# A change to a kernel

A Trainium2 kernel in raw Bass. Each change is traced through the code before it is run; then its result is given, and at the end why.

## The inputs

From the reference program:

~~~python
kernel_name = 'mk_conv_seq_d4_conv_nhwc96_r2_2deded'
~~~

The reference program's inputs, by name, type and shape:

~~~text
x: float32 [8, 64, 64, 48]
L0_conv_w_qkv: float32 [48, 144]
L0_conv_b_qkv: float32 [144]
L0_conv_w_ln: float32 [48, 48]
L0_conv_b_ln: float32 [48]
L0_conv_bn_gamma: float32 [48]
L0_conv_bn_beta: float32 [48]
L0_conv_bn_mean: float32 [48]
L0_conv_bn_var: float32 [48]
L0_conv_w1: float32 [1, 1, 96, 96]
L0_conv_b1: float32 [96]
L0_conv_w2: float32 [3, 3, 96, 96]
L0_conv_b2: float32 [96]
L0_conv_w3: float32 [1, 1, 96, 48]
L0_conv_b3: float32 [48]
L1_conv_dw_kernel: float32 [3, 3, 1, 48]
L1_conv_dw_bias: float32 [48]
L1_conv_pw_kernel: float32 [1, 1, 48, 48]
L1_conv_pw_bias: float32 [48]
L1_conv_gamma: float32 [48]
L1_conv_beta: float32 [48]
L1_conv_moving_mean: float32 [48]
L1_conv_moving_var: float32 [48]
L2_conv_Wr: float32 [48, 4]
L2_conv_br: float32 [4]
L2_conv_Wpw: float32 [4, 48, 192]
L2_conv_bpw: float32 [4, 192]
L2_conv_Wdw: float32 [4, 3, 3, 192]
L2_conv_bdw: float32 [4, 192]
L2_conv_Wpwl: float32 [4, 192, 48]
L2_conv_bpwl: float32 [4, 48]
L2_conv_g1: float32 [192]
L2_conv_b1: float32 [192]
L2_conv_m1: float32 [192]
L2_conv_v1: float32 [192]
L2_conv_g2: float32 [192]
L2_conv_b2: float32 [192]
L2_conv_m2: float32 [192]
L2_conv_v2: float32 [192]
L2_conv_g3: float32 [48]
L2_conv_b3: float32 [48]
L2_conv_m3: float32 [48]
L2_conv_v3: float32 [48]
L3_conv_dw_kernel: float32 [3, 3, 1, 48]
L3_conv_dw_bias: float32 [48]
L3_conv_pw_kernel: float32 [1, 1, 48, 48]
L3_conv_pw_bias: float32 [48]
L3_conv_gamma: float32 [48]
L3_conv_beta: float32 [48]
L3_conv_moving_mean: float32 [48]
L3_conv_moving_var: float32 [48]
~~~

## The kernel

This version passes the check below. Parts that the changes do not touch are left out, as marked.

~~~python
from contextlib import ExitStack
import concourse.bass as bass
from concourse import mybir
F32 = mybir.dt.float32
F32R = mybir.dt.float32r
ALU = mybir.AluOpType
ACT = mybir.ActivationFunctionType
AX = mybir.AxisListType
IMAGES, H, W, C = 8, 64, 64, 48
C2 = 2 * C
TOKENS = H * W
PAIRS = H // 2
HALF = TOKENS // 2
STEP = 2
RUN = PAIRS // STEP
EXPERTS = 4
# ... lines 17 to 21 left out
BANK = 512
CHUNKS = TOKENS // BANK
PCHUNKS = HALF // BANK
ROWS = BANK // W
Q_AT, X_AT, ONE_AT, K_AT, TOK = 0, C, 2 * C, 2 * C + 1, 3 * C + 1
ODD_AT = 64
P2 = ODD_AT + C
SUMS = 2 * C + 1
BN_EPS = 1e-3
SLOPE = 0.2
L0, L1, L3, L2 = 0, 1, 2, 3
# ... lines 33 to 52 left out
    def __init__(self, banks, readers, first_free=False):
        assert len(readers) % 2 == 0
        self.banks, self.readers, self.first_free = banks, readers, first_free
    def bank(self, k):
        return self.banks[k % 2]
    def take(self, pe, image, k):
        sem, each, nth = self.readers[k - 2]
# ... lines 60 to 64 left out
class Chain:
    def __init__(self, sem, each):
        self.sem, self.each = sem, each
    def begin(self, engine, image):
        self.engine, self.image, self.k = engine, image, 0
    def __call__(self, instruction):
        instruction.then_inc(self.sem, 1)
        self.k += 1
        self.engine.wait_ge(self.sem, self.image * self.each + self.k)
    def end(self):
        assert self.k == self.each, self.k
# ... lines 76 to 80 left out
def conv_chain_kernel(nc, a, out):
    ctx = ExitStack()
    with ctx:
        def sb(name, shape, dt=F32):
            return ctx.enter_context(nc.sbuf_tensor(name, shape, dt))
        def sem(name):
            return ctx.enter_context(nc.semaphore(name))
# ... lines 88 to 92 left out
        ones = sb("ones", [128, 128])
# ... lines 94 to 102 left out
        wva_aug = sb("wva_aug", [SUMS, C2])
# ... lines 104 to 108 left out
        wt_h, wt_l = ({n: sb(f"wt_{part}{n}", [128, 5, P2], F32R) for n in (L1, L3)} for part in "hl")
        conv_bias = sb("conv_bias", [P2, 2])
        wpw = sb("wpw", [C2, EXPERTS, M])
        wr, br = sb("wr", [P2, EXPERTS]), sb("br", [128, EXPERTS])
        wpl = sb("wpl", [128, EXPERTS, 2, C])
        lin, lin_const = sb("lin", [128, Y_ALL, EXPERTS]), sb("lin_const", [128, Y_ALL])
        s1, s2, u, r = (sb(n, [128, k, 2 * RUN]) for n, k in (("s1", 2), ("s2", 1), ("u", 2), ("r", 1)))
        twin = sb("twin", [P2, C])
        gt, gm = sb("gt", [SUMS, C]), sb("gm", [SUMS, C])
        rk = sb("rk", [C, 1])
        msum, mean = sb("msum", [P2, PCHUNKS]), sb("mean", [P2, 1])
        rwz, rw = sb("rwz", [128, EXPERTS]), sb("rw", [128, EXPERTS])
        dyn = sb("dyn", [128, Y_ALL])
        routed = sb("routed", [P2, M])
        wk, mean_b, gs = routed[0:C2, :], routed[:, 0:128], routed[:, 0:SUMS]
        ew_h, ew_l = (sb(n, [C2, E_ALL], F32R) for n in ("ew_h", "ew_l"))
        mixed = sb("mixed", [128, 2 * C])
        pk = mixed[:, :].rearrange("p (c f) -> p c f", c=2)
        prod = mixed[:, 0:Y_ALL * EXPERTS].rearrange("p (y e) -> p y e", e=EXPERTS)
        pc = sb("pc", [128, 3, C])
        with nc.sbuf_tensor("y1_low", [128, (H + 2) * WP], F32R) as y1_low:
            y1_l = y1_low[0:C2, :].rearrange("p (h w) -> p h w", w=WP)
        tok = sb("tok", [128, RUN, 2, TOK])
        xcm = sb("xcm", [P2 + 1, RUN * 128])
        xq = sb("xq", [C2 + 1, 2, BANK])
        y1_buffers = sb("y1", [P2, Y1_BUFFERS, BANK])
        y1, x2_m = y1_buffers[0:C2, :, :], y1_buffers[:, 0:2, :]
        y1_parts = sb("y1_parts", [128, 2, H + 2, WP], F32R)
        y1_h, y1_h_again = (y1_parts[0:C2, part, :, :] for part in range(2))
        y2 = [t[0:C2, 0:2, :].rearrange("p a n -> p (a n)") for t in (xq, y1)]
        v = sb("v", [P2, 2, BANK])
        a_parts = {n: sb(f"a_parts{n}", [128, 2, PAIRS + 2, WP], F32R) for n in (L1, L3)}
        a_h, a_l = ({n: a_parts[n][0:P2, part, :, :] for n in (L1, L3)} for part in range(2))
        b_parts = y1_parts[:, :, 1:PAIRS + 1, :]
        x2 = [sb(f"x2_{name}", [C2, PAIRS, WP], F32R) for name in ("even", "odd")]
        x2_h, x2_l = (y1_parts[0:P2, part, PAIRS + 1:H + 1, 1:W + 1] for part in range(2))
# ... lines 145 to 154 left out
        def scratch(partitions, width):
            at = scratch_used[0]
# ... lines 157 to 172 left out
        banks = [ctx.enter_context(nc.psum_tensor(f"bank{n}", [128, BANK], F32)) for n in range(8)]
# ... lines 174 to 179 left out
        xt_done, qk_done, g_done, m2_done, xqt_done = (sem(n) for n in ("xt_done", "qk_done", "g_done", "m2_done", "xqt_done"))
        conv1_done, conv2_done, w3_done, l1_done = (sem(n) for n in ("conv1_done", "conv2_done", "w3_done", "l1_done"))
        rw_done, expand_done, project_done, l3_done, outt_done = (sem(n) for n in ("rw_done", "expand_done", "project_done", "l3_done", "outt_done"))
        xcm_ready, squared, q4_ready, root_q, root_k = (sem(n) for n in ("xcm_ready", "squared", "q4_ready", "root_q", "root_k"))
        norm_q, norm_k = sem("norm_q"), sem("norm_k")
        u_ready, q_scaled, k_scaled = sem("u_ready"), sem("q_scaled"), sem("k_scaled")
        gs_ready, gt_done = sem("gs_ready"), sem("gt_done")
# ... lines 187 to 190 left out
        b_copied = {n: [sem(f"b{n}_copied{m}") for m in range(PCHUNKS)] for n in (L1, L3)}
        x2_ready, x2h_ready, x2l_ready, x2_copied = (sem(n) for n in ("x2_ready", "x2h_ready", "x2l_ready", "x2_copied"))
        mean_ready, rwz_ready, rw_ready = (sem(n) for n in ("mean_ready", "rwz_ready", "rw_ready"))
        tap1_ready, edge_cleared, y1l_edges = sem("tap1_ready"), sem("edge_cleared"), sem("y1l_edges")
        apart_copied, shifts_copied = ([sem(f"{n}_copied{p}") for p in range(PIECES)] for n in ("apart", "shifts"))
        diag_ready, taps_done = sem("diag_ready"), sem("taps_done")
        h1b_ready, h1a_ready, h2_ready = (sem(n) for n in ("h1b_ready", "h1a_ready", "h2_ready"))
# ... lines 198 to 204 stand in the diff
        tap_step, x2_read = sem("tap_step"), sem("x2_read")
        A_XT, A_QK, A_G, A_M2, A_XQ = 0, 4, 12, 13, 14
        ring_a = Ring(banks[0:2], [(xcm_ready, 4, n + 1) for n in range(4)]
                      + [(squared, 16, 2 * n + 2) for n in range(8)]
                      + [(gt_ready, 2, 2), (w1_ready, 1, 1)]
                      + [(xq_ready, CHUNKS, n + 1) for n in range(CHUNKS)])
        B_W3, B_L1, B_RW, B_HALO, B_E = 0, (4, 5, 6, 7), 8, 9, 10
        ring_b = Ring(banks[2:4], [(v_ready, PCHUNKS, n + 1) for n in range(PCHUNKS)]
                      + [(x2_ready, PCHUNKS, n + 1) for n in range(PCHUNKS)]
                      + [(rwz_ready, 1, 1), (h1b_ready, 6, 2)]
                      + [(h1b_ready, 6, n + 3) for n in range(4)] + [(h1a_ready, 8, n + 1) for n in range(8)])
# ... lines 216 to 225 stand in the diff
        def in_turn(*units):
            return [(n, t) for t in range(TAPS) for n in units if t > 0 or n < OTHER_UNITS]
        def one_ahead(first, second, order):
            taps = {first: iter(range(1, TAPS)), second: iter(range(1, TAPS))}
            return [(n, next(taps[n])) for n in order]
        STEPS = in_turn(0, 2) + in_turn(1, 3) + one_ahead(4, 5, (4, 4, 5, 4, 4, 5, 4, 5, 4, 5, 4, 5, 4, 5, 5, 5))
# ... lines 232 to 238 stand in the diff
                r0 = n * UNIT_ROWS
                return h1b, dwb[:, r0:r0 + UNIT_ROWS, :], 1, r0
# ... lines 241 to 253 left out
        def last_value(n, t):
            return TAP_STEPS * LAST + LAST_STEPS.index((n, t)) + 1
        LAST = IMAGES - 1
# ... lines 257 to 265 left out
        def outc_of(image):
            return xcm[0:P2, :] if image is LAST - 1 else outc
# ... lines 268 to 328 left out
        def tokens(at, outer=()):
            return columns(tok[:, :, :, :], at, [*outer, [TOK, 2 * RUN], [1, C]])
        def token(par, i, at, n):
            return tok[:, i, par, at:at + n]
        def after(engine, semaphore, value):
            if not isinstance(value, int) or value > 0:
                engine.wait_ge(semaphore, value)
# ... lines 336 to 341 left out
        def _(dve):
            for n, tile in enumerate(cleared_tiles):
                nc.vector.memset(tile[:], 0.0).then_inc(cleared, 1)
            steps = [0]
            def step(instruction, name=None):
                instruction.then_inc(prep_dve, 1)
                steps[0] += 1
                dve.wait_ge(prep_dve, steps[0])
# ... lines 350 to 444 left out
            def prepare_experts():
# ... lines 446 to 449 left out
                step(nc.vector.tensor_tensor(pick[:, ODD_AT:P2], ident[0:C2, 0:C], ident[0:C2, C:C2], ALU.add))
                dve.wait_ge(prep_pe, 15)
                step(nc.vector.tensor_tensor(wpw[:, :, :], wpw[:, :, :], columns(banks[7][0:C2, :], 192, [[0, EXPERTS], [1, M]]), ALU.mult))
                step(nc.vector.tensor_tensor(wpl[:, :, :, :].rearrange("p e c f -> p (e c) f"),
                                             wpl[:, :, :, :].rearrange("p e c f -> p (e c) f"),
                                             columns(banks[7][:, :], 128, [[0, 2 * EXPERTS], [1, C]]), ALU.mult))
# ... lines 456 to 458 left out
                for c in range(2):
                    w_in = colm[:, c, U_WDW:U_ROWS].rearrange("p (e t) -> p t e", e=EXPERTS)
                    step(nc.vector.tensor_scalar(lin[:, Y_DW + c * TAPS:Y_DW + (c + 1) * TAPS, :], w_in,
                                                 invm[:, c, 1:2], None, ALU.mult))
                    step(nc.vector.tensor_scalar(lin[:, Y_DWB + c, :], colm[:, c, U_BDW:U_BDW + EXPERTS], invm[:, c, 1:2], None, ALU.mult))
                    step(nc.vector.tensor_scalar(lin[:, Y_B1 + c, :], colm[:, c, U_BPW:U_BPW + EXPERTS], invm[:, c, 0:1], None, ALU.mult))
                    step(nc.vector.tensor_copy(lin_const[:, Y_DWB + c:Y_DWB + c + 1], shiftm[:, c, 1:2]))
                    step(nc.vector.tensor_copy(lin_const[:, Y_B1 + c:Y_B1 + c + 1], shiftm[:, c, 0:1]))
                step(nc.vector.tensor_scalar(lin[0:P2, Y_B3, :], col96[:, T_BPWL:T_BPWL + EXPERTS], inv96[:, L2:L2 + 1], None, ALU.mult))
                step(nc.vector.tensor_copy(lin_const[0:P2, Y_B3:Y_B3 + 1], shift96[:, L2:L2 + 1]))
                step(nc.vector.memset(h1a[:, 0:H + 2:H + 1, :], 0.0))
                step(nc.vector.memset(h1a[:, :, 0:WP:WP - 1], 0.0))
# ... lines 471 to 482 stand in the diff
                nc.vector.tensor_scalar_max(s2[:, 0, :], s2[:, 0, :], 1e-12).then_inc(norm_q, 1)
                attn_chain.end()
            def norms_end(image):
                attn2_chain.begin(dve, image)
                dve.wait_ge(root_q, image + 1)
                attn2_chain(nc.vector.reciprocal(r[:, 0, :], s2[:, 0, :]))
                attn2_chain(nc.vector.tensor_tensor(r[:, 0, :], r[:, 0, :], u[:, 0, :], ALU.mult))
                q = tokens(Q_AT)
                nc.vector.tensor_tensor(q, q, columns(r[:, :, :], 0, [[1, 2 * RUN], [0, C]]), ALU.mult).then_inc(q_scaled, 1)
                attn2_chain.end()
            def sums_apart(image):
                bank = ring_a.bank(A_G)
                dve.wait_ge(g_done, 2 * image + 2)
                for at in (0, ODD_AT):
                    nc.vector.tensor_copy(gs[at:at + C, :], bank[at:at + C, 0:SUMS]).then_inc(gs_ready, 1)
            def sums_out(image):
                bank = ring_a.bank(A_G)
                both_parities = bank[0:SUMS, 128:128 + C]
                dve.wait_ge(gt_done, image + 1)
                nc.vector.tensor_copy(gt[:, :], both_parities).then_inc(gt_ready, 1)
                nc.vector.tensor_tensor(gm[:, :], both_parities, gram_mask[:, :], ALU.mult).then_inc(gt_ready, 1)
# ... lines 504 to 507 left out
            def conv1_weights(image):
                bank = ring_a.bank(A_M2)
                dve.wait_ge(root_k, image + 1)
                nc.vector.reciprocal(rk[:, :], rk[:, :]).then_inc(rk_ready, 1)
                dve.wait_ge(rk_ready, image + 1)
                nc.vector.tensor_scalar(w1_cur[0:C, :], bank[0:C, 0:C2], rk[:, 0:1], None, ALU.mult).then_inc(w1_ready, 1)
            def depthwise_at(image, place, steps=slice(None)):
                if image is not None:
                    done = sum(steps_at[:place])
                    chosen = range(done, done + steps_at[place])[steps]
                    depthwise(image, chosen.start, chosen.stop)
            def depthwise(image, s0, s1):
                for s in range(s0, s1):
# ... lines 521 to 528 left out
                    if t == 0:
                        nc.vector.tensor_scalar(dst, tap_input(n, 0), weight, dyn[:, Y_DWB + c:Y_DWB + c + 1],
                                                ALU.mult, ALU.add).then_inc(tap_step, 1)
                    else:
                        if (n, t - 1) in STEPS:
                            dve.wait_ge(tap_step, step_value(image, n, t - 1))
                        nc.vector.scalar_tensor_tensor(out=dst, in0=tap_input(n, t), scalar=weight,
                                                       in1=dst, op0=ALU.mult, op1=ALU.add).then_inc(tap_step, 1)
            def depthwise_last(chosen):
                for n, t in LAST_STEPS[chosen]:
                    taps, dst, c = last_unit(n)
                    weight = dyn_last[:, Y_DW + c * TAPS + t:Y_DW + c * TAPS + t + 1]
                    if t == 1 and n >= OTHER_UNITS:
                        dve.wait_ge(tap1_ready, (UNITS - 2) * LAST + n - 2)
                    if t == 0:
                        nc.vector.tensor_scalar(dst, taps[0], weight, dyn_last[:, Y_DWB + c:Y_DWB + c + 1],
                                                ALU.mult, ALU.add).then_inc(tap_step, 1)
                    else:
                        if (n, t - 1) in LAST_STEPS:
                            dve.wait_ge(tap_step, last_value(n, t - 1))
                        nc.vector.scalar_tensor_tensor(out=dst, in0=taps[t], scalar=weight,
                                                       in1=dst, op0=ALU.mult, op1=ALU.add).then_inc(tap_step, 1)
            def halo_out(f):
                bank = ring_b.bank(B_HALO)
                dve.wait_ge(expand_done, 13 * f + 1)
                for n, (half, r) in enumerate(((slice(0, M2), PAIRS + 1), (slice(M2, M1), 0))):
                    nc.vector.tensor_scalar(h1b[half, r, 1:W + 1], bank[half, n * W:(n + 1) * W],
                                            dyn_of(f)[half, Y_B1 + 1:Y_B1 + 2], 0.0, ALU.add, ALU.max).then_inc(h1b_ready, 1)
            def h1b_rows(f, n):
# ... lines 558 to 560 left out
                nc.vector.tensor_scalar(h1b[:, r0:r0 + 2 * ROWS - 1:2, 1:W + 1],
                                        ring_b.bank(B_E + n)[:, :].rearrange("p (j w) -> p j w", w=W),
                                        dyn_of(f)[:, Y_B1 + 1:Y_B1 + 2], 0.0, ALU.add, ALU.max).then_inc(h1b_ready, 1)
            def conv1_out(image, f):
# ... lines 565 to 568 left out
                for k in range(CHUNKS + 1):
# ... lines 570 to 575 left out
                    dve.wait_ge(y1_slope, CHUNKS * image + k)
# ... lines 577 to 579 left out
                if image is not None:
                    dve.wait_ge(y1_max, CHUNKS * image + CHUNKS)
                    dve.wait_ge(y1h_ready, CHUNKS * image + CHUNKS)
                    nc.vector.tensor_tensor(y1_view(y1_l, CHUNKS - 1), y1_tokens(CHUNKS - 1),
                                            y1_view(y1_h, CHUNKS - 1).bitcast(F32), ALU.subtract).then_inc(y1l_last, 1)
            def conv2_out(f, back):
                for k in range(CHUNKS):
# ... lines 587 to 593 left out
                    dve.wait_ge(y2_slope, CHUNKS * f + k + 1)
                    dst = y2[(k // 2) % 2][:, (k % 2) * BANK:(k % 2 + 1) * BANK]
                    nc.vector.scalar_tensor_tensor(out=dst, in0=ring_c.bank(C_2 + k)[0:C2, :],
                                                   scalar=b2c[:, 0:1], in1=dst,
                                                   op0=ALU.add, op1=ALU.max).then_inc(y2_ready, 1)
                    if k >= 2 and k % 2 == 0:
                        w3_out(f, k // 2 - 1)
            def w3_out(f, m):
# ... lines 602 to 604 left out
                nc.vector.scalar_tensor_tensor(
                    out=v[:, m % 2, :], in0=ring_b.bank(B_W3 + m)[0:P2, :], scalar=col0[:, Z_B3:Z_B3 + 1],
                    in1=xcm[0:P2, m * BANK:(m + 1) * BANK], op0=ALU.add, op1=ALU.add).then_inc(v_ready, 1)
# ... lines 608 to 610 left out
            def low_part(hi, lo, src, m):
                rows = slice(m * ROWS + 1, (m + 1) * ROWS + 1)
# ... lines 613 to 615 left out
            def l3_low_part(b, m):
                dve.wait_ge(v3_ready, PCHUNKS * b + m + 1)
                dve.wait_ge(ah3_ready, PCHUNKS * b + m + 1)
                low_part(a_h[L3], a_l[L3], v, m).then_inc(al3_ready, 1)
            def x2_low_part(f, m):
                dve.wait_ge(x2h_ready, PCHUNKS * f + m + 1)
                rows = slice(m * ROWS, (m + 1) * ROWS)
                nc.vector.tensor_tensor(x2_l[:, rows, :], x2_m[:, m % 2, :].rearrange("p (j w) -> p j w", w=W),
                                        x2_h[:, rows, :].bitcast(F32), ALU.subtract).then_inc(x2l_ready, 1)
            def mean_out(f):
# ... lines 626 to 636 stand in the diff
                    chain(nc.vector.scalar_tensor_tensor(out=dst, in0=src[:, e, :], scalar=rw[0:dst.shape[0], e:e + 1],
                                                         in1=dst, op0=ALU.mult, op1=ALU.add))
            def mix_weights(f):
                weight_chain.begin(dve, f)
                dve.wait_ge(rw_ready, f + 1)
                weight_chain(nc.vector.tensor_tensor(prod[:, :, :], lin[:, :, :], columns(rw[:, :], 0, [[0, Y_ALL], [1, EXPERTS]]), ALU.mult))
                weight_chain(nc.vector.tensor_reduce(dyn_of(f), prod[:, :, :], axis=AX.X, op=ALU.add))
                weight_chain(nc.vector.tensor_tensor(dyn_of(f), dyn_of(f), lin_const[:, :], ALU.add))
                mix(weight_chain, wk[:, :], wpw[:, :, :])
                parts = ((slice(0, M1), slice(0, M1)), (slice(E_OTHER, E_OTHER + M2), slice(M1, M)))
                for dst, src in parts:
                    weight_chain(nc.vector.tensor_copy(ew_h[:, dst], wk[:, src]))
                for dst, src in parts:
                    weight_chain(nc.vector.tensor_tensor(ew_l[:, dst], wk[:, src], ew_h[:, dst].bitcast(F32), ALU.subtract))
                weight_chain.end()
            def mix_project(f):
                project_weight_chain.begin(dve, f)
                mix(project_weight_chain, pk[:, :, :].rearrange("p c f -> p (c f)"),
                    wpl[:, :, :, :].rearrange("p e c f -> p e (c f)"))
                project_weight_chain.end()
            def project_weights():
                nc.vector.tensor_copy(pc[:, 0, :], pk[:, 0, :]).then_inc(pc_ready, 1)
                for half in range(2):
                    nc.vector.tensor_scalar(pc[:, 1 + half, :], pk[:, 1, :], mask_half[:, half:half + 1], None, ALU.mult)\
                        .then_inc(pc_ready, 1)
            def iteration(f, attn, back):
                conv2_out(f, back)
                if attn is not None:
                    nc.vector.memset(tok[:, :, :, ONE_AT], 1.0)
                depthwise_at(back, BY_PROJECT)
                w3_out(f, PCHUNKS - 1)
                depthwise_at(back, BY_PROJECT + 1)
                l1_low_part(f, PCHUNKS - 1)
                depthwise_at(back, BY_PROJECT + 2)
                x2_low_part(f, 0)
                if back is not None:
                    l3_low_part(back, 0)
# ... lines 674 to 699 stand in the diff
                conv1_weights(attn)
                h1b_rows(f, 1)
                conv1_out(attn, f)
            def last_iteration(f, back):
                conv2_out(f, back)
                depthwise_at(back, BY_PROJECT)
                w3_out(f, PCHUNKS - 1)
                depthwise_at(back, BY_PROJECT + 1)
                l1_low_part(f, PCHUNKS - 1)
                depthwise_at(back, BY_PROJECT + 2)
                x2_low_part(f, 0)
                l3_low_part(back, 0)
                depthwise_at(back, BY_PROJECT + 3)
                x2_low_part(f, 1)
# ... lines 714 to 725 stand in the diff
                h1b_rows(f, 0)
                l3_low_part(back, 3)
                for n in range(1, 4):
                    h1b_rows(f, n)
                mix_project(f)
                dve.wait_ge(project_done, 2 * PCHUNKS * f)
                project_weights()
                dve.wait_ge(h1b_ready, H1B_WRITES * (f + 1))
                third, fourth = LAST_STEPS.index((4, 5)), LAST_STEPS.index((4, 8))
                depthwise_last(slice(0, third))
                l3_low_part(f, 0)
                depthwise_last(slice(third, fourth))
                l3_low_part(f, 1)
                depthwise_last(slice(fourth, None))
                for m in range(2, PCHUNKS):
# ... lines 741 to 746 stand in the diff
            sums_out(0)
            norm_of_k(0)
# ... lines 749 to 755 left out
            last_iteration(LAST, LAST - 1)
# ... lines 757 to 762 left out
        def load_x(sp, image):
            src = x_rows(image)
            wait(sp, conv2_done, CHUNKS * image)
            for at, of in ((X_AT, 0), (TOK + X_AT - ODD_AT, 0), (TOK + X_AT, 1)):
                for j in range(STEP):
                    dst = columns(tok[j * W:(j + 1) * W, :, :, :], at, [[2 * TOK, RUN], [1, C]])
# ... lines 769 to 785 left out
        def copy_thirds(sp, image):
            wait(sp, edge_cleared, image + 1)
            for p in range(PIECES):
# ... lines 789 to 791 left out
                wait(sp, y1h_ready, CHUNKS * image + 2 * p + 2)
# ... lines 793 to 817 left out
        def store(sp, image, chunks=range(4)):
            wait(sp, ot_ready, 4 * image + chunks.stop)
# ... lines 820 to 825 left out
        def beside_l1(sp, f, quarters):
            for m in quarters:
# ... lines 828 to 830 left out
                wait(sp, conv2_done, CHUNKS * f + m + 2)
                copy_beside(sp, L1, m)
        def beside_l3(sp, b, l1_images, quarters=range(PCHUNKS)):
            for m in quarters:
                wait(sp, l1_done, PCHUNKS * l1_images - 3 + m)
                chunks = min(m + 2, PCHUNKS)
                wait(sp, ah3_ready, PCHUNKS * b + chunks)
# ... lines 838 to 840 left out
        def _(sp):
# ... lines 842 to 866 left out
            def iteration(f, attn, back):
# ... lines 868 to 879 left out
                if attn is not None:
                    copy_thirds(sp, attn)
# ... lines 882 to 884 left out
            beside_l1(sp, LAST, range(PCHUNKS))
            beside_l3(sp, LAST - 1, IMAGES, (0,))
            copy_x2(sp, LAST, 0)
            copy_x2(sp, LAST, 1)
            beside_l3(sp, LAST - 1, IMAGES, range(1, PCHUNKS))
            store(sp, LAST - 1)
            beside_l3(sp, LAST, IMAGES)
            store(sp, LAST, range(3))
            store(sp, LAST, range(3, 4))
            sp.wait_ge(stored, 16 * STORES * (IMAGES + 1))
        @block.gpsimd
        def _(pool):
# ... lines 897 to 900 left out
                                    base=0, pattern=[[-1, 128]], channel_multiplier=1).then_inc(masks_ready, 1)
            nc.gpsimd.affine_select(out=gram_mask[:, :], in_=gram_mask[:, :], compare_op=ALU.not_equal, fill=1.0,
# ... lines 903 to 909 stand in the diff
                zeros = y1_l.bitcast(F32)
                for k in range(POOL_CHUNKS):
                    pool.wait_ge(y1h_ready, CHUNKS * image + k + 1)
                    pool.wait_ge(y1_max, CHUNKS * image + k + 1)
# ... lines 914 to 928 left out
        def _(pe):
# ... lines 930 to 940 left out
            nc.tensor.matmul(banks[5][0:SUMS, 0:C2], p1[:, :], w1a[:, :], start=True, stop=True).then_inc(prep_pe, 1)
# ... lines 942 to 966 left out
            def attention_scores(image, groups):
                for n in groups:
                    bank = ring_a.take(pe, image, A_QK + n)
                    if n % 2 == 0:
                        pe.wait_ge(xcm_ready, 4 * image + n // 2 + 1)
                    for m in range(2):
                        i = 2 * n + m
                        last = nc.tensor.matmul(bank[:, m * 2 * C2:(m + 1) * 2 * C2], xcm[:, i * 128:(i + 1) * 128],
                                                qkw[:, :], start=True, stop=True)
                    last.then_inc(qk_done, 1)
            def attention_sums(image, runs):
                bank = ring_a.bank(A_G)
                if runs.start == 0:
                    ring_a.take(pe, image, A_G)
                    pe.wait_ge(k_scaled, image + 1)
                for i in runs:
                    for par, at in enumerate((0, ODD_AT)):
                        last = nc.tensor.matmul(bank[at:at + C, 0:SUMS], token(par, i, K_AT, C), token(par, i, X_AT, SUMS),
                                                start=i == 0, stop=i == RUN - 1)
                        if i == RUN - 1:
                            last.then_inc(g_done, 1)
            def attention_gather(image):
                pe.wait_ge(gs_ready, 2 * image + 2)
                nc.tensor.matmul(ring_a.bank(A_G)[0:SUMS, 128:128 + C], gs[:, :], twin[:, :], start=True, stop=True).then_inc(gt_done, 1)
            def attention_weights(image, back):
                bank = ring_a.take(pe, image, A_M2)
                if back is not None:
                    pe.wait_ge(outc_ready, PCHUNKS * back + 1)
                pe.wait_ge(gt_ready, 2 * image + 2)
                nc.tensor.matmul(bank[0:C, 0:C2], gt[:, :], wva_aug[:, :], start=True, stop=True)
                nc.tensor.matmul(bank[0:C, C2:C2 + 1], gm[:, :], ones[0:SUMS, 0:1], start=True, stop=True).then_inc(m2_done, 1)
            def conv1(image, f):
                for k in range(CHUNKS + 1):
                    if image is not None and k < CHUNKS:
# ... lines 1001 to 1004 left out
                        for m in range(4):
                            last = nc.tensor.transpose(bank[0:C2, m * 128:(m + 1) * 128],
                                                       token(par, i0 + m, Q_AT, C2), ident[:, :])
                        last.then_inc(xqt_done, 1)
                    if image is not None and k > 0:
# ... lines 1010 to 1015 stand in the diff
                    for n in expand_beside[k] if f is not None else ():
                        expand(f, n)
            def conv2(image):
                pe.wait_ge(edge_cleared, image + 1)
                for k in range(CHUNKS):
                    bank = ring_c.take(pe, image, C_2 + k)
                    piece = min((k + 1) // 2, PIECES - 1)
                    def pixels(kh, kw):
                        return slice(k * ROWS + kh, k * ROWS + kh + ROWS), slice(kw, kw + W)
                    if k % 2 == 1 or k == 0:
                        pe.wait_ge(apart_copied[piece], 48 * (image + 1))
                    for part, wgt in enumerate((w2_l, w2_h)):
                        for t in range(TAPS):
                            rows, cols = pixels(t // 3, t % 3)
                            nc.tensor.matmul(bank[0:C2, :], wgt[:, t, :], y1_parts[:, part, rows, cols],
                                             start=part + t == 0, stop=False)
# ... lines 1032 to 1039 left out
            def w3(image, m):
                bank = ring_b.take(pe, image, B_W3 + m)
                pe.wait_ge(y2_ready, CHUNKS * image + 2 * m + 2)
                rows = y2[m % 2].rearrange("p (j b w) -> p j b w", b=2, w=W)
                for par in range(2):
                    last = nc.tensor.matmul(bank[par * ODD_AT:(par + 1) * ODD_AT, :], w3p[:, :], rows[:, :, par, :], start=True, stop=True)
# ... lines 1046 to 1054 stand in the diff
                    rows = slice(m * ROWS, (m + 1) * ROWS)
                    for n, (wgt, part) in enumerate(((wt_h, 0), (wt_l, 0), (wt_h, 1))):
                        own, beside = a_parts[layer][:, part, 1:PAIRS + 1, :], b_parts[:, part, :, :]
                        for kw in range(3):
                            nc.tensor.matmul(bank[0:P2, :], wgt[layer][:, kw, :], own[:, rows, kw:kw + W],
                                             start=n + kw == 0, stop=False)
                        nc.tensor.matmul(bank[0:P2, :], wgt[layer][:, 3, :], beside[:, rows, 1:W + 1], start=False, stop=False)
                        last = nc.tensor.matmul(bank[0:P2, :], wgt[layer][:, 4, :], beside[:, rows, 2:W + 2], start=False, stop=n == 2)
                    last.then_inc(done, 1)
            def routing(image):
                bank = ring_b.take(pe, image, B_RW)
                pe.wait_ge(mean_ready, image + 1)
                nc.tensor.matmul(bank[:, 0:EXPERTS], mean_b[:, :], wr[:, :], start=True, stop=True).then_inc(rw_done, 1)
            def expand_rows(out_ap, at, par, rows, start, stop):
                src = x2[par][:, rows, 1:W + 1]
                nc.tensor.matmul(out_ap, ew_h[:, at:at + M1], src, start=start, stop=False)
                return nc.tensor.matmul(out_ap, ew_l[:, at:at + M1], src, start=False, stop=stop)
            def expand_halo(image):
                pe.wait_ge(weight_chain.sem, weight_chain.each * (image + 1))
                pe.wait_ge(x2_copied, 16 * X2_COPIES * (image + 1))
                bank = ring_b.take(pe, image, B_HALO)
                half = PAIRS // 2
                expand_rows(bank[:, 0:W], E_OTHER, 0, slice(half, half + 1), True, True)
                expand_rows(bank[:, W:2 * W], E_BOTTOM, 1, slice(half - 1, half), True, True).then_inc(expand_done, 1)
            def expand(image, n):
                bank = ring_b.take(pe, image, B_E + n)
                par, g = n % 2, (n if n < 4 else n - 4) // 2
                parts = (((E_OTHER, g), (E_BOTTOM, g + 2)) if n < 4 else ((0, g),))
                for part, (at, g) in enumerate(parts):
                    last = expand_rows(bank[:, :], at, par, slice(g * ROWS, (g + 1) * ROWS), part == 0, part == len(parts) - 1)
                last.then_inc(expand_done, 1)
            def last_taps(image, chosen):
                pe.wait_ge(diag_ready, TAPS)
# ... lines 1088 to 1093 stand in the diff
                                                h1a[:, r0:r0 + ROWS, t % 3:t % 3 + W], start=t == 0, stop=t == TAPS - 1)
                    last.then_inc(taps_done, 1)
            def project_x2(bank, m):
                rows = slice(m * ROWS, (m + 1) * ROWS)
                nc.tensor.matmul(bank[0:P2, :], pick[:, :], x2[1][:, rows, 1:W + 1], start=True, stop=False)
                return nc.tensor.matmul(bank[0:C, :], pick[:, ODD_AT:P2], x2[0][:, rows, 1:W + 1], start=False, stop=False)
            def project(image, chunks, begun=False):
                for m in chunks:
                    bank = banks[PROJECT_BANKS[m]] if begun else ring_d.take(pe, image, D_P + m)
                    if m == 0:
                        pe.wait_ge(pc_ready, 3 * image + 3)
                    pe.wait_ge(h2_ready, UNITS * image + (LAST_FINISHED if image is LAST else FINISHED)[m])
# ... lines 1106 to 1110 left out
                    for n, (part, src) in enumerate(((0, first), (1 + m // 2, other))):
                        for par in range(2):
                            last = nc.tensor.matmul(bank[par * ODD_AT:par * ODD_AT + C, :], pc[:, part, :], src[:, :, par, :],
# ... lines 1114 to 1116 left out
            def out_tokens(image, chunks):
                for n in chunks:
                    bank = ring_d.take(pe, image, D_OUT[n])
                    pe.wait_ge(outc_ready, PCHUNKS * image + n + 1)
# ... lines 1121 to 1124 left out
            def l1(image, chunks):
                pair_conv(image, L1, ring_b, B_L1, l1_done, chunks)
            def l3(image, chunks):
                pair_conv(image, L3, ring_d, D_L3, l3_done, chunks)
# ... lines 1129 to 1133 left out
            def iteration(f, attn, back):
                conv2(f)
                if back is None:
                    pe.wait_ge(prep_dve, marks["pairs"])
                    pe.wait_ge(wt_placed, 16 * WT_COPIES)
                    nc.tensor.matmul(banks[7][:, 128:128 + C], ones[0:C, :], norm3[:, :], start=True, stop=True).then_inc(prep_pe, 1)
                    for n in range(2):
                        rows, cols = slice(0, (M1, M2)[n]), slice(n * M1, (M1, M)[n])
                        nc.tensor.matmul(banks[7][0:C2, 192 + cols.start:192 + cols.stop], ones[rows, 0:C2], norm1[rows, cols],
# ... lines 1143 to 1145 left out
                w3(f, PCHUNKS - 1)
                l1(f, (0, 1))
# ... lines 1148 to 1168 stand in the diff
                    l3(back, (3,))
                attention_weights(attn, back)
# ... lines 1171 to 1177 left out
                conv1(attn, f)
            def last_iteration(f, back):
# ... lines 1180 to 1182 left out
                l1(f, (0, 1))
                project(back, (1,))
                l1(f, (2, 3))
# ... lines 1186 to 1188 left out
                routing(f)
# ... lines 1190 to 1218 left out
        def _(act):
# ... lines 1220 to 1222 left out
            def x_out(image, chunks):
                for n in chunks:
                    act.wait_ge(xt_done, 4 * image + n + 1)
                    nc.scalar.activation(xcm[0:P2, n * BANK:(n + 1) * BANK], ring_a.bank(A_XT + n)[0:P2, :], ACT.Copy)\
                        .then_inc(xcm_ready, 1)
            def scores_out(image, groups):
                for n in groups:
                    act.wait_ge(qk_done, 8 * image + n + 1)
                    src = ring_a.bank(A_QK + n)[:, 0:4 * C2].rearrange("p (m b s c) -> p m b s c", m=2, b=2, s=2)
                    for s, at in enumerate((Q_AT, K_AT)):
                        dst = columns(tok[:, :, :, :], 4 * n * TOK + at, [[2 * TOK, 2], [TOK, 2], [1, C]])
                        nc.scalar.activation(dst, src[:, :, :, s, :], ACT.Square).then_inc(squared, 1)
            def fourth_powers(image):
                act.wait_ge(squared, 16 * image + 16)
                nc.scalar.activation(q4.rearrange("p (n c) -> p n c", c=C), tokens(Q_AT), ACT.Square).then_inc(q4_ready, 1)
# ... lines 1238 to 1240 left out
            def root_of_k(image):
                act.wait_ge(norm_k, image + 1)
                nc.scalar.activation(rk[:, :], rk[:, :], ACT.Sqrt, scale=float(TOKENS)).then_inc(root_k, 1)
            def conv1_slope(image, f):
                for k in range(CHUNKS + 1):
                    if image is not None and k < CHUNKS:
                        act.wait_ge(xqt_done, CHUNKS * image + k + 1)
                        if k >= 2:
                            act.wait_ge(conv1_done, CHUNKS * image + k - 1)
                        nc.scalar.activation(xq[0:C2, k % 2, :], ring_a.bank(A_XQ + k)[0:C2, :], ACT.Copy).then_inc(xq_ready, 1)
                    if image is not None and k > 0:
                        act.wait_ge(conv1_done, CHUNKS * image + k)
# ... lines 1253 to 1284 left out
            def conv2_slope(f, back):
# ... lines 1286 to 1288 left out
                for k in range(CHUNKS):
                    act.wait_ge(conv2_done, CHUNKS * f + k + 1)
# ... lines 1291 to 1310 left out
            def project_affine(b, l1_images, m):
# ... lines 1312 to 1316 left out
                bank = banks[PROJECT_BANKS[m]] if b is LAST - 1 and m >= 2 else ring_d.bank(D_P + m)
                src, bias = bank[0:P2, :], dyn_of(b)[0:P2, Y_B3:Y_B3 + 1]
                nc.scalar.activation(v[:, m % 2, :], src, ACT.Relu, bias=bias).then_inc(v3_ready, 1)
                nc.scalar.activation(a_h[L3][:, m * ROWS + 1:(m + 1) * ROWS + 1, 1:W + 1],
                                     src.rearrange("p (j w) -> p j w", w=W), ACT.Relu, bias=bias).then_inc(ah3_ready, 1)
            def l1_out(f, chunks):
                for m in chunks:
# ... lines 1324 to 1326 left out
                    nc.scalar.activation(x2_m[:, m % 2, :], ring_b.bank(B_L1[m])[0:P2, :], ACT.Identity,
# ... lines 1328 to 1332 left out
            def route(f):
                act.wait_ge(rwz_ready, f + 1)
                nc.scalar.activation(rw[:, :], rwz[:, :], ACT.Sigmoid).then_inc(rw_ready, 1)
# ... lines 1336 to 1342 stand in the diff
                    l3_out(b, (m,))
                    tokens_out(b, (m - 1,))
            def tokens_out(b, chunks):
                for n in chunks:
                    act.wait_ge(outt_done, 4 * b + n + 1)
                    src = columns(ring_d.bank(D_OUT[n])[:, :], 0, [[ODD_AT, 2], [P2, 4], [1, C]])
                    dst = columns(ot_of(b), 4 * n * C, [[RUN * C, 2], [C, 4], [1, C]])
                    nc.scalar.activation(dst, src, ACT.Copy).then_inc(ot_ready, 1)
            def h1a_rows(f, n):
# ... lines 1352 to 1354 left out
                nc.scalar.activation(h1a[:, r0:r0 + 2 * ROWS - 1:2, 1:W + 1],
                                     ring_b.bank(B_E + n)[:, :].rearrange("p (j w) -> p j w", w=W), ACT.Relu,
                                     bias=dyn_of(f)[:, Y_B1:Y_B1 + 1]).then_inc(h1a_ready, 1)
            def iteration(f, attn, back):
# ... lines 1359 to 1362 left out
                l1_out(f, (0,))
                if back is not None:
# ... lines 1365 to 1374 stand in the diff
                if back is not None:
                    finish_unit(back, 5)
                    project_affine(back, f + 1, 2)
# ... lines 1378 to 1386 stand in the diff
                if back is not None:
                    l3_and_tokens_out(back, (2, 3))
                if attn is not None:
                    root_of_k(attn)
# ... lines 1391 to 1393 left out
                conv1_slope(attn, f)
            def last_iteration(f, back):
# ... lines 1396 to 1405 left out
                route(f)
# ... lines 1407 to 1468 left out
~~~

## The check

Each version is built for the chip and then run in the instruction-level simulator with its race detector on. The run must end, and the outputs must be finite and agree with the reference within bounds. A version can fail by a data race, a semaphore race, a deadlock, NaN or inf, wrong values, a read of memory that it has not written, or a refusal by the build. The simulator fills memory that was never written with NaN and refuses most reads of bytes that still belong to an earlier tile.

## Change 1, to the kernel above

~~~diff
--- before.py
+++ after.py
@@ -198,7 +198,7 @@
         v3_ready, ah3_ready, al3_ready = (sem(n) for n in ("v3_ready", "ah3_ready", "al3_ready"))
         sync_waits = sem("sync_waits")
         outc_ready, ot_ready, stored = sem("outc_ready"), sem("ot_ready"), sem("stored")
-        attn_chain, attn2_chain = Chain(sem("attn_chain"), 5), Chain(sem("attn2_chain"), 2)
+        attn_chain, attn2_chain = Chain(sem("attn_chain"), 7), Chain(sem("attn2_chain"), 2)
         weight_chain = Chain(sem("weight_chain"), 11)
         rk_ready, mean_sum, pc_ready = sem("rk_ready"), sem("mean_sum"), sem("pc_ready")
         project_weight_chain = Chain(sem("project_weight_chain"), 4)
@@ -216,10 +216,12 @@
         C_1, C_2 = 0, 8
         ring_c = Ring(banks[4:6], [(y1_max, CHUNKS, n + 1) for n in range(CHUNKS)]
                       + [(y2_ready, CHUNKS, n + 1) for n in range(CHUNKS)])
-        D_P, D_L3, D_OUT = 0, (4, 5, 7, 9), (6, 8, 10, 11)
+        D_P, D_L3, D_OUT = 0, {0: 4, 2: 6}, (5, 7, 8, 9)
         ring_d = Ring(banks[6:8], [(ah3_ready, PCHUNKS, n + 1) for n in range(PCHUNKS)]
-                      + [(outc_ready, PCHUNKS, 1), (outc_ready, PCHUNKS, 2), (ot_ready, 4, 1), (outc_ready, PCHUNKS, 3),
-                         (ot_ready, 4, 2), (outc_ready, PCHUNKS, 4), (ot_ready, 4, 3), (ot_ready, 4, 4)], first_free=True)
+                      + [(outc_ready, PCHUNKS, 1), (ot_ready, 4, 1), (outc_ready, PCHUNKS, 3),
+                         (ot_ready, 4, 2), (ot_ready, 4, 3), (ot_ready, 4, 4)], first_free=True)
+        def l3_bank(m):
+            return banks[4 + m // 2] if m % 2 else ring_d.bank(D_L3[m])
         UNIT_ROWS = 2 * ROWS
         OTHER_UNITS = PAIRS // UNIT_ROWS
         UNITS = OTHER_UNITS + H // UNIT_ROWS
@@ -232,7 +234,7 @@
         TAP_STEPS = len(STEPS)
         FINISHED = {0: 2, 1: 4, 2: 5, 3: 6}
         BY_CONV1, BY_CONV2, BY_PROJECT = 0, CHUNKS, 2 * CHUNKS
-        steps_at = (0,) * CHUNKS + (6, 3, 3, 4, 3, 4, 3, 3) + (2, 3, 2, 3, 11)
+        steps_at = (0,) * CHUNKS + (6, 3, 3, 4, 3, 4, 3, 3) + (2, 3, 2, 3, 4, 7)
         assert sum(steps_at) == TAP_STEPS
         def unit(n):
             if n < OTHER_UNITS:
@@ -471,12 +473,16 @@
             def norms_begin(image):
                 attn_chain.begin(dve, image)
                 dve.wait_ge(squared, 16 * image + 16)
-                attn_chain(nc.vector.tensor_reduce(s1[:, :, :], tokens(Q_AT, [[K_AT - Q_AT, 2]]), axis=AX.X, op=ALU.add))
-                attn_chain(nc.vector.tensor_scalar_add(s1[:, :, :], s1[:, :, :], 1e-7))
-                nc.vector.reciprocal(u[:, :, :], s1[:, :, :]).then_inc(u_ready, 1)
+                sums_of_squares(image, 1, K_AT)
+            def sums_of_squares(image, part, at):
+                attn_chain(nc.vector.tensor_reduce(s1[:, part, :], tokens(at), axis=AX.X, op=ALU.add))
+                attn_chain(nc.vector.tensor_scalar_add(s1[:, part, :], s1[:, part, :], 1e-7))
+                nc.vector.reciprocal(u[:, part, :], s1[:, part, :]).then_inc(u_ready, 1)
+            def norms_of_q_begin(image):
+                sums_of_squares(image, 0, Q_AT)
             def norms_of_q(image):
                 dve.wait_ge(q4_ready, image + 1)
-                dve.wait_ge(u_ready, image + 1)
+                dve.wait_ge(u_ready, 2 * image + 2)
                 attn_chain(nc.vector.tensor_reduce(s2[:, 0, :], q4.rearrange("p (n c) -> p n c", c=C), axis=AX.X, op=ALU.add))
                 attn_chain(nc.vector.tensor_tensor(s2[:, 0, :], s2[:, 0, :], u[:, 0, :], ALU.mult))
                 attn_chain(nc.vector.tensor_tensor(s2[:, 0, :], s2[:, 0, :], u[:, 0, :], ALU.mult))
@@ -626,11 +632,12 @@
                 dve.wait_ge(x2_ready, PCHUNKS * f + PCHUNKS)
                 nc.vector.tensor_reduce(mean[:, :], msum[:, :], axis=AX.X, op=ALU.add).then_inc(mean_sum, 1)
                 dve.wait_ge(mean_sum, f + 1)
-                nc.vector.tensor_scalar(mean_b[:, :], ones[0:P2, :], mean[:, 0:1], 1.0 / TOKENS, ALU.mult, ALU.mult)\
-                    .then_inc(mean_ready, 1)
+                nc.vector.scalar_tensor_tensor(out=mean_b[:, :], in0=ones[0:P2, :], scalar=mean[:, 0:1], in1=ones[0:P2, :],
+                                               op0=ALU.mult, op1=ALU.mult).then_inc(mean_ready, 1)
             def route(f):
                 dve.wait_ge(rw_done, f + 1)
-                nc.vector.tensor_tensor(rwz[:, :], ring_b.bank(B_RW)[:, 0:EXPERTS], br[:, :], ALU.add).then_inc(rwz_ready, 1)
+                nc.vector.scalar_tensor_tensor(out=rwz[:, :], in0=ring_b.bank(B_RW)[:, 0:EXPERTS], scalar=1.0 / TOKENS, in1=br[:, :],
+                                               op0=ALU.mult, op1=ALU.add).then_inc(rwz_ready, 1)
             def mix(chain, dst, src):
                 chain(nc.vector.tensor_scalar(dst, src[:, 0, :], rw[0:dst.shape[0], 0:1], None, ALU.mult))
                 for e in range(1, EXPERTS):
@@ -674,26 +681,38 @@
                 depthwise_at(back, BY_PROJECT + 3)
                 x2_low_part(f, 1)
                 if back is not None:
+                    depthwise_at(back, BY_PROJECT + 4)
                     l3_low_part(back, 1)
-                    depthwise_at(back, BY_PROJECT + 4)
+                    depthwise_at(back, BY_PROJECT + 5)
                 else:
                     prepare_experts()
                 norms_begin(attn)
                 if back is not None:
                     l3_low_part(back, 2)
+                norms_of_q_begin(attn)
                 mean_out(f)
                 x2_low_part(f, 2)
                 if back is not None:
                     l3_low_part(back, 3)
                 x2_low_part(f, 3)
-                route(f)
-                mix_weights(f)
-                mix_project(f)
-                project_weights()
-                norms_of_q(attn)
-                sums_apart(attn)
-                norms_end(attn)
-                sums_out(attn)
+                if back is None:
+                    sums_apart(attn)
+                    route(f)
+                    sums_out(attn)
+                    norms_of_q(attn)
+                    mix_weights(f)
+                    mix_project(f)
+                    project_weights()
+                    norms_end(attn)
+                else:
+                    route(f)
+                    mix_weights(f)
+                    mix_project(f)
+                    project_weights()
+                    norms_of_q(attn)
+                    sums_apart(attn)
+                    norms_end(attn)
+                    sums_out(attn)
                 halo_out(f)
                 norm_of_k(attn)
                 h1b_rows(f, 0)
@@ -714,12 +733,13 @@
                 l3_low_part(back, 1)
                 depthwise_at(back, BY_PROJECT + 4, steps=slice(0, 3))
                 x2_low_part(f, 2)
-                depthwise_at(back, BY_PROJECT + 4, steps=slice(3, 5))
+                depthwise_at(back, BY_PROJECT + 4, steps=slice(3, None))
+                depthwise_at(back, BY_PROJECT + 5, steps=slice(0, 1))
                 mean_out(f)
                 x2_low_part(f, 3)
-                depthwise_at(back, BY_PROJECT + 4, steps=slice(5, 8))
+                depthwise_at(back, BY_PROJECT + 5, steps=slice(1, 4))
                 route(f)
-                depthwise_at(back, BY_PROJECT + 4, steps=slice(8, None))
+                depthwise_at(back, BY_PROJECT + 5, steps=slice(4, None))
                 mix_weights(f)
                 l3_low_part(back, 2)
                 halo_out(f)
@@ -741,6 +761,7 @@
                     l3_low_part(f, m)
             prepare_conv2()
             norms_begin(0)
+            norms_of_q_begin(0)
             norms_of_q(0)
             norms_end(0)
             sums_apart(0)
@@ -903,7 +924,7 @@
                                     base=-(C + 1), pattern=[[-1, C]], channel_multiplier=1).then_inc(masks_ready, 1)
             def scale_k(image):
                 pool.wait_ge(squared, 16 * image + 16)
-                pool.wait_ge(u_ready, image + 1)
+                pool.wait_ge(u_ready, 2 * image + 1)
                 k = tokens(K_AT)
                 nc.gpsimd.tensor_tensor(k, k, columns(u[:, :, :], 2 * RUN, [[1, 2 * RUN], [0, C]]), ALU.mult).then_inc(k_scaled, 1)
             def split_y1(image):
@@ -1010,6 +1031,8 @@
                         if k == 1:
                             pe.wait_ge(w1_ready, image + 1)
                         bank = ring_c.take(pe, image, C_1 + k - 1)
+                        if f is not None and k <= 2:
+                            after(pe, outc_ready, PCHUNKS * (f - 1) + 2 * k)
                         pe.wait_ge(xq_ready, CHUNKS * image + k)
                         nc.tensor.matmul(bank[0:C2, :], w1_cur[:, :], xq[:, (k - 1) % 2, :], start=True, stop=True)\
                             .then_inc(conv1_done, 1)
@@ -1046,9 +1069,9 @@
                     last.then_inc(w3_done, 1)
             def pair_conv(image, layer, ring, places, done, chunks):
                 for m in chunks:
-                    if layer == L3 and image is LAST - 1 and m == 0:
-                        pe.wait_ge(ah3_ready, PCHUNKS * image + 1)
-                        bank = ring.bank(places[m])
+                    if layer == L3 and (m % 2 or image is LAST - 1 and m == 0):
+                        pe.wait_ge(ah3_ready, PCHUNKS * image + m + 1)
+                        bank = l3_bank(m)
                     else:
                         bank = ring.take(pe, image, places[m])
                     pe.wait_ge(b_copied[layer][m], 16 * B_COPIES * (image + 1))
@@ -1088,6 +1111,8 @@
                 pe.wait_ge(h1a_ready, H1A_WRITES * (image + 1))
                 for nth in chosen:
                     n, b = PE_CHUNKS[nth], PE_BANKS[nth]
+                    if b == 4:
+                        pe.wait_ge(outc_ready, PCHUNKS * (LAST - 1) + 2)
                     for t in range(TAPS):
                         r0 = n * ROWS + t // 3
                         last = nc.tensor.matmul(banks[b][:, :], tap_diag[:, t * 128:(t + 1) * 128],
@@ -1148,21 +1173,24 @@
                 if back is not None:
                     project(back, (1,))
                 transpose_x(attn, range(4))
-                attention_scores(attn, range(4))
-                l1(f, (2,))
-                attention_scores(attn, range(4, 8))
-                l1(f, (3,))
-                if back is not None:
+                if back is not None:
+                    attention_scores(attn, range(4))
+                    l1(f, (2,))
+                    attention_scores(attn, range(4, 8))
+                    l1(f, (3,))
                     project(back, (2, 3))
                     l3(back, (0,))
-                routing(f)
-                attention_sums(attn, range(RUN // 2))
-                if back is not None:
+                    routing(f)
+                    attention_sums(attn, range(RUN))
                     l3(back, (1,))
                     out_tokens(back, (0,))
-                attention_sums(attn, range(RUN // 2, RUN))
-                if back is not None:
                     l3(back, (2,))
+                else:
+                    attention_scores(attn, range(8))
+                    l1(f, (2, 3))
+                    attention_sums(attn, range(RUN))
+                    routing(f)
+                if back is not None:
                     out_tokens(back, (1,))
                 attention_gather(attn)
                 if back is not None:
@@ -1336,7 +1364,7 @@
             def l3_out(b, chunks):
                 for m in chunks:
                     act.wait_ge(l3_done, PCHUNKS * b + m + 1)
-                    nc.scalar.activation(outc_of(b)[:, m * BANK:(m + 1) * BANK], ring_d.bank(D_L3[m])[0:P2, :], ACT.Identity,
+                    nc.scalar.activation(outc_of(b)[:, m * BANK:(m + 1) * BANK], l3_bank(m)[0:P2, :], ACT.Identity,
                                          bias=conv_bias[:, 1:2], scale=inv96[:, L3:L3 + 1]).then_inc(outc_ready, 1)
             def l3_and_tokens_out(b, chunks):
                 for m in chunks:
@@ -1365,10 +1393,11 @@
                     finish_unit(back, 1)
                     finish_unit(back, 3)
                 l1_out(f, (1,))
+                x_out(attn, range(4))
+                scores_out(attn, range(4))
                 if back is not None:
                     project_affine(back, f + 1, 1)
-                x_out(attn, range(4))
-                scores_out(attn, range(8))
+                scores_out(attn, range(4, 8))
                 if back is not None:
                     finish_unit(back, 4)
                 l1_out(f, (2,))
@@ -1378,9 +1407,11 @@
                 l1_out(f, (3,))
                 if back is not None:
                     project_affine(back, f + 1, 3)
+                if back is None:
+                    fourth_powers(attn)
                 route(f)
-                fourth_powers(attn)
-                if back is not None:
+                if back is not None:
+                    fourth_powers(attn)
                     l3_out(back, (0,))
                     l3_and_tokens_out(back, (1,))
                 root_of_q(attn)
~~~

### Trace

1. Hunks, in order.
 - `attn_chain` count goes from 5 to 7.
 - Ring D shrinks to ten places; L3 chunks 1 and 3 move to `banks[4]` and `banks[5]` through `l3_bank`.
 - `steps_at` splits 11 into 4, 7.
 - The norms are split into a K part and a Q part; `u_ready` now rises twice per image.
 - `mean_out` and `route` move the factor `1.0 / TOKENS` from `mean_b` to `rwz`.
 - DVE `iteration` is reordered, with a separate order for `back is None`; `last_iteration` is re-sliced; the prologue adds `norms_of_q_begin(0)`.
 - Pool `scale_k` waits for `2 * image + 1`.
 - `conv1` gains an `outc_ready` wait; `pair_conv` takes odd L3 chunks outside the ring; `last_taps` gains a wait for bank 4.
 - PE `iteration` is reordered, also with a separate `back is None` order.
 - ACT: `l3_out` reads `l3_bank(m)`; `scores_out` is split; `fourth_powers` comes before `route` on the first trip.

2. Chain count. `sums_of_squares` makes two chained steps, called for K and for Q, so four. `norms_of_q` makes three: the reduce and two multiplies. 4 + 3 = 7, so `assert self.k == self.each` holds. The prologue calls all three pieces as well.

3. `u_ready`. Image i raises it to 2i+1 after K's reciprocal and 2i+2 after Q's, both on DVE in order. Pool's `pool.wait_ge(u_ready, 2 * image + 1)` therefore covers `u[:, 1, :]`, the half it reads at offset `2 * RUN`. Can Pool's in-place write of K meet the Q reduce? Q is columns 0..47 and K is columns 97..144 of each token, so they are disjoint. The K reduce finished before K's `tensor_scalar_add`, by the chain's wait. `norms_of_q` waits for 2i+2. Closed.

4. Step slices. 2+3+2+3+11 = 21 = 2+3+2+3+4+7, so the sum is unchanged. The last iteration took 0:3, 3:5, 5:8, 8:11 of the eleven; it now takes 0:3 and 3:4 of the four, then 0:1, 1:4, 4:7 of the seven. Same cuts.

5. Ring D. Place k waits for reader k-2 in the same bank.
 - Place 4 (L3 chunk 0, bank 6) waits for `ah3_ready` 3; place 5 (tokens 0, bank 7) for `ah3_ready` 4.
 - Place 6 (L3 chunk 2) waits for `outc_ready` 1; place 7 for `ot_ready` 1.
 - Place 8 waits for `outc_ready` 3; place 9 for `ot_ready` 2.
 
 PE takes them as l3(0), out 0, l3(2), out 1, which is in order as far as printed.

6. Bank 4 and bank 5 as L3 banks. Are conv2's results still unread when l3(1) writes bank 4? `w3(f, PCHUNKS - 1)` earlier on PE waits for `y2_ready` at 8f+8, so every conv2 bank has been read. The next writer is `conv1`: k = 1 takes bank 4 after `outc_ready` 4(f-1)+2, which is chunk 1 read out; k = 2 takes bank 5 after 4(f-1)+4, which is chunk 3. `last_taps` waits for 26 = 4*6+2 before bank 4. Closed. How the last image's tap results leave those banks is in left-out lines.

7. Routing arithmetic. The matmul is linear, so `rwz = bank / TOKENS + br` equals the former value. In `route` one input is PSUM and one SBUF, which keeps to the Trainium skill's PSUM page limit of one PSUM tensor input per VectorE instruction. In `mean_out` both `ones` inputs start at partition 0, the same quadrant. Legal.

8. First trip (f = 0, attn = 1, back None), as to deadlock.
 - PE: scores 0..7, l1(2, 3), sums, routing, later gather.
 - ACT: `scores_out` for all, `l1_out` 2 and 3, `fourth_powers`, `route`.
 - DVE: norms of K and Q, `mean_out`, low parts, `sums_apart`, `route`, `sums_out`, `norms_of_q`, `mix_weights`.
 
 The sums need `k_scaled`, which needs `u_ready` 3, given early. `route` needs `rw_done`, which needs `mean_ready`, given before `sums_apart`. `sums_out` needs the gather, which needs `gs_ready`. ACT's `route` needs only `rwz_ready`. No cycle in the printed lines.

9. First trip, as to buffers. DVE now runs `sums_apart(attn)` before `route(f)`. Which bytes does it write? The allocation line says `wk, mean_b, gs = routed[0:C2, :], routed[:, 0:128], routed[:, 0:SUMS]`. So `gs`, written by `nc.vector.tensor_copy(gs[at:at + C, :], ...)` for at = 0 and 64, covers partitions 0..47 and 64..111, columns 0..96 of `routed`. `mean_b` is columns 0..127 of all 112 partitions of the same tensor.

10. Who still reads `mean_b` then? PE's `routing(f)`: `nc.tensor.matmul(bank[:, 0:EXPERTS], mean_b[:, :], wr[:, :], ...)`, after `mean_ready` 1. What must DVE have seen before it writes `gs`? Only `dve.wait_ge(g_done, 2 * image + 2)`, which is 4 for image 1. That count is reached by the final matmuls of `attention_sums(attn, range(RUN))`. In the new `else` branch those come before `routing(f)` on PE, so `g_done` reaching 4 says nothing of the routing matmul.

11. Does any other wait order them? Between `mean_out` and `sums_apart` DVE has `x2_low_part(f, 2)` and `(f, 3)`, which wait for `x2h_ready`, fed by ACT from L1. Neither follows `rw_done`. The wait that would order them, `dve.wait_ge(rw_done, f + 1)` in `route`, is issued after `sums_apart`. Before the change `route(f)` preceded `sums_apart`, and the `else: route(f) ...` branch for later trips keeps that order, so only the first trip is exposed. The Trainium skill's architecture page says that engines run in parallel and synchronize only through semaphores; here a PE read and a DVE write of the same SBUF bytes have none between them.

12. The other uses of `routed` on that trip. `mix_weights` writes `wk` after `sums_out` waited for `gt_done`, so the gather has read `gs`; and after `rw_ready`, so routing is finished. On later trips `sums_apart` follows `mix_weights` on DVE, past `rw_done`. These close.

13. Weighing. The unordered pair in steps 9 to 11 is present on every build and occurs in the first iteration: DVE's write of `gs` against PE's read of `mean_b`. If the write lands first, the routing weights of image 0 would also be wrong, but the race detector meets the pair first. No deadlock or illegal operand was found. The forecast is a data race on `routed`.

Verdict before the run: it fails with a data race (chance of passing: 4 in 100).

### Result

The version failed with a data race.

~~~text
RaceCondition: Single-core race (core 0)
WRITE(routed) without proper synchronization with prior op READ(routed) which is PE instruction #425, but this WRITE is only synchronized with PE instructions through #424.
Prior Instruction I-2719 :  PE Matmult wait:S[mean_ready]>=1 out=[dt.float32@bank2_set:[[512, 128], [1, 4]]] in=[dt.float32@wr_set:[[4, 112], [1, 4]], dt.float32@routed_set:[[192, 112], [1, 128]]] start_tensor_calc=True stop_tensor_calc=True tile_size=(128, 128) tile_position=(0, 0)  update:S[rw_done]++1
Current Instruction I-421 : DVE TensorCopy wait:S[g_done]>=4 out=[dt.float32@routed_set:[[192, 48], [1, 97]]] in=[dt.float32@bank0_set:[[512, 48], [1, 97]]]  update:S[gs_ready]++1
~~~

## Trying a fix

Steps 9 to 11 found it: DVE's `gs` copy (I-421, `g_done` at 4) overwrites `routed` while PE's routing matmul (I-2719, #425) reads `mean_b`; the wait covers only #424. DVE must see `rw_done` first. Swapping two DVE calls keeps PE's new order.

~~~diff
--- before.py
+++ after.py
@@ -697,6 +697,6 @@
                 x2_low_part(f, 3)
                 if back is None:
+                    route(f)
                     sums_apart(attn)
-                    route(f)
                     sums_out(attn)
                     norms_of_q(attn)
~~~

`route(0)` waits for `rw_done` at 1, the routing matmul's own increment, before `gs` is written. No cycle arises: PE's sums need only earlier squares and `k_scaled`, routing needs `mean_ready`, and the gather comes later on PE. No count changes. A second fault may remain, chiefly in `fourth_powers` now preceding ACT's `route`, since the place of `q4` is left out, or in the last image's use of banks 4 and 5. Chance of passing: 87 in 100.

The patched version passed the check.

The pass confirms the ordering: `rw_done` is waited for before `gs` is written, and the forecast's doubts about `q4` and banks 4 and 5 raised no error in the check; the patched version was not run on a chip. The swap cures the fault. It gives up the first trip's `sums_apart` ahead of `route`, and keeps PE's sums ahead of routing. Putting `routing(f)` before `attention_sums` on PE would also order the pair.

## Why change 1 failed

The deciding rule is the one on the Trainium skill's architecture page: engines run in parallel and synchronize only through semaphores, so before one engine overwrites bytes that another engine reads under an alias, a wait must order the write after the last read. Before the change, `route(f)` stood ahead of `sums_apart(attn)` and supplied it. A chip is exposed too: a copy that lands before the matmul has read its operand would give wrong routing weights for image 0; not run there.

The trace in hindsight. The outcome and its cause were both reached. Steps 9 to 11 decided it, and they hold. Step 12's account of the remaining uses of `routed` holds on the printed waits. Step 6 left the last image's use of banks 4 and 5 to unprinted lines, and step 8's freedom from deadlock rested on printed lines alone. The patched version keeps the bank use and PE's first-trip order, and it passed, so neither shows a fault in the simulator.

To carry over. When a change reorders stages on any engine, list the names that alias one buffer and check that each overwriting stage is still ordered, by a wait of its own or through earlier waits, after the last reader of the bytes that it overwrites.
